# A change to a kernel

A Trainium2 kernel in raw Bass. Each change is traced through the code before it is run; then its result is given, and at the end why.

## The inputs

From the reference program:

~~~python
kernel_name = 'mk_gnn_preln_d2_gnn_r32_623a99'
~~~

The reference program's inputs, by name, type and shape:

~~~text
x: float32 [3125, 64]
src: int32 [103125]
dst: int32 [103125]
edge_attr_64: float32 [103125, 64]
edge_weight: float32 [103125]
L0_gnn_We1: float32 [192, 64]
L0_gnn_be1: float32 [64]
L0_gnn_We2: float32 [64, 64]
L0_gnn_be2: float32 [64]
L0_gnn_We3: float32 [64, 64]
L0_gnn_be3: float32 [64]
L0_gnn_Wn1: float32 [128, 64]
L0_gnn_bn1: float32 [64]
L0_gnn_Wn2: float32 [64, 64]
L0_gnn_bn2: float32 [64]
L0_gnn_Wn3: float32 [64, 64]
L0_gnn_bn3: float32 [64]
L1_gnn_var_u: float32 [64, 8]
L1_gnn_var_c: float32 [8]
L1_gnn_var_w: float32 [8, 64, 64]
L1_gnn_var_b: float32 [64]
~~~

## The kernel

This version passes the check below. Parts that the changes do not touch are left out, as marked.

~~~python
from contextlib import ExitStack
import concourse.bass as bass
from concourse import mybir
F32 = mybir.dt.float32
I32 = mybir.dt.int32
BF16 = mybir.dt.bfloat16
ALU = mybir.AluOpType
ACT = mybir.ActivationFunctionType
AX_X = mybir.AxisListType.X
N = 3125
E = 103125
D = 64
M = 8
P = 125
NB = N // P
NT = E // P
TG = 3
NG = NT // TG
GE = TG * P
PAIRS = NG // 2
TRASH = N
LANES = 128
ROWS = N + 2 * P
IC = 75
NIC = NT // IC
DC = D + 1
ZC = M * D
RB = 4
TURNS = NG // RB
WG = 16
WM = WG * M
PARTS = 3
WP = WG * PARTS
ROUND = 1.5 * 2.0 ** 23
CB = 4
NCH = -(-NB // CB)
CW = CB * P
OB = 7
NOC = -(-NB // OB)
EPS = 1e-5
KEY = 4096.0
LL = 64
HV = D + M
HW = HV + 2 * LL
SHIFTS = TURNS - 2
EP = E // P
def chunk_blocks(c):
    return range(c * CB, min(NB, c * CB + CB))
def chunk_cols(c):
    return c * CW, min(N, c * CW + CW)
def out_blocks(c):
    return c * OB, min(NB, c * OB + OB)
def build_gnn(nc, a, out):
    tA = nc.dram_tensor("table_src", (N, D), F32, kind="Internal").ap()
    tB = nc.dram_tensor("table_dst", (N, D), F32, kind="Internal").ap()
    tU = nc.dram_tensor("table_logit_src", (N, M), F32, kind="Internal").ap()
    tB3 = nc.dram_tensor("table_dst_parts", (N * PARTS, D), BF16, kind="Internal").ap()
    tU3 = nc.dram_tensor("table_logit_src_parts", (N * PARTS, M), BF16, kind="Internal").ap()
    tV = nc.dram_tensor("table_logit_dst", (N, M), F32, kind="Internal").ap()
    tZ = nc.dram_tensor("table_value_dst", (N * M, D), F32, kind="Internal").ap()
    tZrow = tZ.rearrange("(n m) f -> n (m f)", m=M)
    tH = nc.dram_tensor("table_node_and_list", (N, HW), F32, kind="Internal").ap()
    tE = nc.dram_tensor("keys_and_weights", (2 * (E + LL),), F32, kind="Internal").ap()
    tE1 = tE.rearrange("(r c) -> r c", c=1)
    tK = nc.dram_tensor("keys", (E + EP,), F32, kind="Internal").ap()
    sum0 = [nc.dram_tensor(f"sum0_{q}", (ROWS, DC), F32, kind="Internal").ap() for q in range(TG)]
    sum1 = [nc.dram_tensor(f"sum1_{q}", (ROWS, D), F32, kind="Internal").ap() for q in range(TG)]
    with ExitStack() as ctx:
        def sb(name, shape, dt=F32):
            return ctx.enter_context(nc.sbuf_tensor(name, shape, dt))
        def sem(name):
            return ctx.enter_context(nc.semaphore(name))
        bank = [ctx.enter_context(nc.psum_tensor(f"bank{k}", [128, 512], F32)) for k in range(8)]
        ident = sb("ident", [128, 128])
        tri = sb("tri", [P, P])
        ones = sb("ones", [P, P])
        trash = sb("trash", [P, 1])
        w_ab = sb("w_ab", [DC, 2 * D])
        w_ex = sb("w_ex", [128, D])
        w2 = sb("w2", [DC, D])
        w3 = sb("w3", [DC, D])
        wn1h = sb("wn1h", [DC, D])
        wn1a = sb("wn1a", [D, D])
        wn2 = sb("wn2", [DC, D])
        wn3 = sb("wn3", [DC, D])
        w_z = sb("w_z", [DC, M, D])
        w_u = sb("w_u", [DC, 2 * M])
        vb = sb("vb", [P, D])
        eps_col = sb("eps_col", [P, 1])
        iota_g = sb("iota_g", [P, WG])
        part = sb("part", [WP, 1])
        node_of = sb("node_of", [WP, 1])
        no_key = sb("no_key", [1, EP])
        src_i = sb("src_i", [P, NT + RB * TG], I32)
        dst_i = sb("dst_i", [P, NT + RB * TG], I32)
        src_f = sb("src_f", [P, NT])
        dst_f = sb("dst_f", [P, NT])
        wgt = sb("wgt", [P, NT])
        key_back = sb("key_back", [P, NT])
        base_g = sb("base_g", [P, NG])
        base_p = sb("base_p", [WP, NG])
        rel_g = sb("rel_g", [P, NT])
        first_of = sb("first_of", [1, NG], I32)
        span = sb("span", [P, 4])
        flag = sb("flag", [1, 8])
        flag_i = sb("flag_i", [1, 2], I32)
        deg = sb("deg", [P, 2, NB])
        deg_up = sb("deg_up", [P, 2, NB])
        start_i = sb("start_i", [LANES, NB], I32)
        pairs = sb("pairs", [P, SHIFTS + 1])
        proof = sb("proof", [P, 4])
        x = sb("x", [P, NB, D])
        h = sb("h", [P, NB, D])
        hv = sb("hv", [P, NB, HV])
        st = sb("st", [P, 4, NB])
        hT = sb("hT", [DC, N])
        sT = sb("sT", [DC, N])
        nT2 = sb("nT2", [DC, N])
        ab = sb("ab", [P, NB, 2 * D])
        sm = sb("sm", [LANES, TG, NB, DC])
        urow = sb("urow", [P, NB, M])
        sq = ab[:, :, 0:D]
        yT = sT[0:D, :]
        smf = sm[:].rearrange("p q b f -> p (q b f)")
        raw = smf[0:IC, 0:3 * NIC * P].rearrange("p (k c e) -> p k c e", k=3, e=P)
        rawi = ab[0:IC].rearrange("p b f -> p (b f)")[:, 0:2 * NIC * P].bitcast(I32).rearrange(
            "p (k c e) -> p k c e", k=2, e=P)
        KS = smf[0:P, 0:EP + SHIFTS]
        KQ = smf[0:P, EP + SHIFTS:2 * EP + SHIFTS]
        lists = smf[:, 0:NB * 2 * LL].rearrange("p (b f) -> p b f", b=NB)
        X = sb("X", [128, RB, TG, 2 * D])
        XT = sb("XT", [128, RB, GE])
        H1 = sb("H1", [DC, RB, GE])
        H2 = sb("H2", [P, RB, TG, DC])
        KBT = sb("KBT", [WP, RB, GE], I32)
        OT = sb("OT", [WP, RB, GE], BF16)
        BW = sb("BW", [WP, RB, D], BF16)
        OE = sb("OE", [P, RB, TG, WG])
        slot_s = sb("slot_s", [LANES, RB, TG], I32)
        G = sb("G", [LANES, RB, TG, HW])
        UW = sb("UW", [WP, RB, M], BF16)
        EQW = sb("EQW", [P, TG, 2, LL])
        found = sb("found", [P, NT, 2])
        Q = sb("Q", [P, 2, TG, M, WG])
        R = sb("R", [DC, M, RB, WG])
        L = sb("L", [P, RB, TG, M])
        EX = sb("EX", [P, RB, TG, M])
        r4 = sb("r4", [P, 5, TG])
        g_list = G[0:P, :, :, HV:HW].rearrange("p j q (k t) -> p j q k t", t=2)
        Y = sb("Y", [P, 2, TG, D])
        KB = sb("KB", [P, 2, GE], I32)
        S = sb("S", [P, 2, TG, P])
        SL = sb("SL", [P, TG, P])
        dd = sb("dd", [P, 4, TG])
        C = sb("C", [P, 2, TG, DC])
        slot_d = sb("slot_d", [P, 2, TG], I32)
        slot_c = sb("slot_c", [P, 2, TG], I32)
        U = sb("U", [P, 2, TG, M])
        V = sb("V", [P, 2, TG, M])
        Z = sb("Z", [P, 2, TG, ZC])
# ... lines 161 to 171 left out
        x_in = sem("x_in")
        const_ready = sem("const_ready")
        pool_memset = sem("pool_memset")
        dve_step = sem("dve_step")
# ... lines 176 to 211 left out
        g_gather = [sem(f"g_gather{j}") for j in range(RB)]
        f_T, f_XT, f_OT, f_h1, f_H1, f_h2, f_H2, f_OE, f_seg, f_acc, f_KQ = (
            sem(f"f_{n}") for n in ("T", "XT", "OT", "h1", "H1", "h2", "H2", "OE", "seg", "acc", "KQ"))
        u_OT, u_U, u_log, u_max, u_L, u_EX, u_EQ, u_EW, u_found, u_sum, u_den, u_rec, u_scale, u_head, u_OH = (
# ... lines 216 to 230 left out
        FIRST = 4
        HALVES = (("'", range(FIRST)), ('"', range(FIRST, NCH)))
        def blocks_in(chunks):
            return chunk_blocks(chunks[0])[0], chunk_blocks(chunks[-1])[-1] + 1
        class Steps:
            def __init__(self):
                self.n, self.at = 0, {}
            def add(self, *names):
                for name in names:
                    self.n += 1
                    self.at[name] = self.n
        dv, ac, pe_ = Steps(), Steps(), Steps()
        LN = ("mean", "xc", "sq", "var", "rstd", "norm", "relu")
# ... lines 244 to 263 left out
                    *(("x1", c) for c in (k - 2,) if c >= 0))
        for half, chunks in HALVES:
            pe_.add(*(("h'T", c) for c in chunks), ("u", half))
        def done_dve(eng, name):
            eng.wait_ge(dve_step, dv.at[name])
        def done_act(eng, name):
            eng.wait_ge(act_step, ac.at[name])
        def done_pe(eng, name):
            eng.wait_ge(pe_step, pe_.at[name])
        DEPTH = 6
        DEPTH1 = 2 * RB + 1
        def over_groups(eng, body, depth=DEPTH):
            for s in range(2 * RB):
                body(s // RB, s % RB)
            with eng.Fori(2, TURNS) as t:
                for j in range(RB):
                    body(t, j)
            for s in range(TURNS * RB, NG + depth):
                body(s // RB, s % RB)
        def back(step, t, j, k):
            jk = (j - k) % RB
            tk = t + (j - k - jk) // RB
            if not isinstance(t, int) or 0 <= RB * tk + jk < NG:
                step(tk, jk)
        def done(eng, counter, t, j, k=0):
            g = RB * t + j - k
            if not isinstance(t, int) or g >= 0:
                eng.wait_ge(counter, g + 1)
        def turns_done(eng, counter, t, j):
            if not isinstance(t, int) or t > 0:
                eng.wait_ge(counter, t)
        def load_flag(eng):
            eng.wait_ge(flag_ready, 1)
            return eng.value_load(flag_i[0:1, 0:1], min_val=0, max_val=1)
        def load_proof(eng):
            eng.wait_ge(proof_ready, 1)
            return eng.value_load(flag_i[0:1, 1:2], min_val=0, max_val=1)
        edge_in = a["edge_attr_64"]
        nodes = "(b p) f -> p b f"
        CONSTS = 17
        WIN_SPAN = []
        WL = 19
        block = ctx.enter_context(nc.Block())
        @block.sync
        def _(sp):
            sp.dma_start(rawi[:, 0], a["src"].rearrange("(c q p) -> q c p", q=IC, p=P)).then_inc(idx_in, 16)
            sp.dma_start(rawi[:, 1], a["dst"].rearrange("(c q p) -> q c p", q=IC, p=P)).then_inc(idx_in, 16)
            sp.dma_start(raw[:, 2], a["edge_weight"].rearrange("(c q p) -> q c p", q=IC, p=P)).then_inc(idx_in, 16)
            sp.dma_start(x[:], a["x"].rearrange(nodes, p=P)).then_inc(x_in, 16)
            We1 = a["L0_gnn_We1"]
            loads = [
                (w_ex[0:D, :], We1[0:D, :]),
                (w_ab[0:D, 0:D], We1[D:2 * D, :]),
                (w_ab[0:D, D:2 * D], We1[2 * D:3 * D, :]),
                (w_ab[D:DC, 0:D], a["L0_gnn_be1"].unsqueeze(0)),
                (w2[0:D, :], a["L0_gnn_We2"]), (w2[D:DC, :], a["L0_gnn_be2"].unsqueeze(0)),
                (w3[0:D, :], a["L0_gnn_We3"]), (w3[D:DC, :], a["L0_gnn_be3"].unsqueeze(0)),
                (wn1h[0:D, :], a["L0_gnn_Wn1"][0:D, :]), (wn1h[D:DC, :], a["L0_gnn_bn1"].unsqueeze(0)),
                (wn1a[:], a["L0_gnn_Wn1"][D:2 * D, :]),
                (wn2[0:D, :], a["L0_gnn_Wn2"]), (wn2[D:DC, :], a["L0_gnn_bn2"].unsqueeze(0)),
                (wn3[0:D, :], a["L0_gnn_Wn3"]), (wn3[D:DC, :], a["L0_gnn_bn3"].unsqueeze(0)),
                (w_z[0:D], a["L1_gnn_var_w"].rearrange("m c d -> c m d")),
                (w_u[0:D, M:2 * M], a["L1_gnn_var_u"]), (w_u[D:DC, M:2 * M], a["L1_gnn_var_c"].unsqueeze(0)),
                (vb[:], a["L1_gnn_var_b"].partition_broadcast(P)),
            ]
            sp.wait_ge(pool_memset, 1)
            for dst, src in loads:
                sp.dma_start(dst, src).then_inc(weights_in, 16)
            done_act(sp, ("ab", NCH - 1))
            sp.dma_start(tA.rearrange(nodes, p=P), ab[:, :, 0:D]).then_inc(tA_out, 16)
            flag_ = load_flag(sp)
            with sp.If(flag_):
                def rows0w(t, j):
                    g = RB * t + j
                    done(sp, f_T, t, j, RB)
                    sp.dma_start(X[0:P, j, :, 0:D], edge_in[bass.ds(g * GE, GE), :].rearrange("(q p) f -> p q f", p=P)
                                 ).then_inc(x_load[j], 16)
                    done(sp, f_OT, t, j, RB)
                    sp.sem_inc(sp_go, 1)
# ... lines 343 to 351 left out
                sp.wait_ge(b_out, 16)
                over_groups(sp, lambda t, j: back(rows0w, t, j, 0))
            with sp.Else():
                sp.dma_start(tB.rearrange(nodes, p=P), ab[:, :, D:2 * D]).then_inc(table_out, 16)
# ... lines 356 to 358 left out
                def rows0(i, j):
                    g = 2 * i + j
                    sp.wait_ge(pe_g[0], g * PE0 + P0_T)
                    sp.wait_ge(dve_g[0], g * DVE0 + D0_S)
                    sp.dma_start(X[0:P, j, :, 0:D], edge_in[bass.ds(g * GE, GE), :].rearrange("(q p) f -> p q f", p=P)
                                 ).then_inc(rows_in[0][j], 16)
                    sp.dma_start(KB[:, j, :], a["dst"][bass.ds(g * GE, GE)].partition_broadcast(P)
                                 ).then_inc(rows_in[0][j], 16)
# ... lines 367 to 383 left out
            def rows1w(t, j):
                g = RB * t + j
                done(sp, u_OT, t, j, RB)
                sp.sem_inc(sp_go, 1)
                sp.dma_start(KBT[:, j, :], a["dst"][bass.ds(g * GE, GE)].partition_broadcast(WP)
                             ).then_inc(kbt_load[1][j], 16)
                done(sp, u_U, t, j, RB)
                sp.sem_inc(sp_go, 1)
                first = sp.value_load(first_of[0:1, bass.ds(g, 1)], min_val=0, max_val=N - WG)
                sp.dma_start(UW[:, j, :], tU3[bass.ds(first * PARTS, WP), :]).then_inc(uw_load[j], 16)
            sp.wait_ge(u_out, 16)
            over_groups(sp, lambda t, j: back(rows1w, t, j, 0))
            proof_ = load_proof(sp)
            with sp.If(proof_):
# ... lines 398 to 407 left out
                def rows1(i, j):
                    g = 2 * i + j
                    sp.wait_ge(dve_g[1], g * DVE1 + D1_S)
                    sp.dma_start(KB[:, j, :], a["src"][bass.ds(g * GE, GE)].partition_broadcast(P)
                                 ).then_inc(rows_in[1][j], 16)
                with sp.Fori(0, PAIRS) as i:
                    rows1(i, 0)
                    rows1(i, 1)
                rows1(PAIRS, 0)
                for q in range(TG):
                    sp.wait_ge(scat[1][q], 16 * NG)
                for q in range(TG):
                    sp.dma_start(sm[0:P, q, :, 0:D], sum1[q][0:N, :].rearrange(nodes, p=P)).then_inc(sums1_in, 16)
            for c in range(NOC):
                b0, b1 = out_blocks(c)
                sp.wait_ge(y_ready, c + 1)
                sp.dma_start(out[b0 * P:b1 * P, :].rearrange(nodes, p=P), h[:, b0:b1, :]).then_inc(y_out, 16)
            sp.wait_ge(y_out, 16 * NOC)
        @block.gpsimd
        def _(pool):
            pool.memset(w_ab[:], 0.0)
            pool.memset(w_u[:], 0.0).then_inc(pool_memset, 1)
            pool.memset(ident[:], 0.0).then_inc(const_ready, 1)
            pool.wait_ge(const_ready, 1)
            pool.affine_select(out=ident[:], in_=ident[:], compare_op=ALU.not_equal, fill=1.0, base=0,
                               pattern=[[-1, 128]], channel_multiplier=1).then_inc(const_ready, 1)
            pool.wait_ge(const_ready, 2)
            pool.memset(tri[:], 1.0).then_inc(const_ready, 1)
            pool.wait_ge(const_ready, 3)
            pool.affine_select(out=tri[:], in_=tri[:], compare_op=ALU.is_gt, fill=0.0, base=0,
                               pattern=[[-1, P]], channel_multiplier=1).then_inc(const_ready, 1)
            pool.iota(trash[:], [[0, 1]], base=TRASH, channel_multiplier=1,
                      allow_small_or_imprecise_dtypes=True).then_inc(const_ready, 1)
            pool.iota(part[:], [[0, 1]], base=0, channel_multiplier=1,
                      allow_small_or_imprecise_dtypes=True).then_inc(const_ready, 1)
            pool.iota(iota_g[:], [[1, WG]], base=0, channel_multiplier=0,
                      allow_small_or_imprecise_dtypes=True).then_inc(const_ready, 1)
            for n, (what, value) in enumerate((
                    (slot_s[:], 0), (start_i[:], 0),
                    (hT[D:DC, :], 1.0), (H1[D:DC, :, :], 1.0), (H2[:, :, :, D:DC], 1.0),
                    (src_i[:, NT:], 0), (sT[:], 0.0), (nT2[D:DC, :], 1.0),
                    (w_z[D:DC], 0.0), (R[:], 0.0))):
                pool.wait_ge(const_ready, CONSTS - 10 + n)
                pool.memset(what, value).then_inc(const_ready, 1)
            def gathers0w(t, j):
                done(pool, slots_ready[0], t, j)
                pool.sem_inc(pool_go, 1)
                for q in range(TG):
                    pool.indirect_dma_start(X[:, j, q, D:2 * D], None, tA,
                                            bass.IndirectOffsetOnAxis(ap=slot_s[:, j, q:q + 1], axis=0)
                                            ).then_inc(gat_a[0][j], 16)
            def gathers1w(t, j):
                done(pool, slots_ready[1], t, j)
                pool.sem_inc(pool_go, 1)
                for q in range(TG):
                    pool.indirect_dma_start(G[:, j, q, :], None, tH,
                                            bass.IndirectOffsetOnAxis(ap=slot_s[:, j, q:q + 1], axis=0)
                                            ).then_inc(g_gather[j], 16)
            def gathers(l, i, j):
                g = 2 * i + j
                pool.wait_ge((slots_ready[0], slots_g)[l], g + 1)
                pool.sem_inc(pool_go, 1)
                for q in range(TG):
                    to_a = X[0:P, j, q, D:2 * D] if l == 0 else U[:, j, q, :]
                    to_b = Y[:, j, q, :] if l == 0 else Z[:, j, q, :]
                    pool.indirect_dma_start(to_a, None, tA if l == 0 else tU,
                                            bass.IndirectOffsetOnAxis(ap=slot_s[0:P, j, q:q + 1], axis=0)
                                            ).then_inc(gat_a[l][j], 16)
                    pool.indirect_dma_start(to_b, None, tB if l == 0 else tZrow,
                                            bass.IndirectOffsetOnAxis(ap=slot_d[:, j, q:q + 1], axis=0)
                                            ).then_inc(gat_b[l][j], 16)
                    if l == 1:
                        pool.indirect_dma_start(V[:, j, q, :], None, tV,
                                                bass.IndirectOffsetOnAxis(ap=slot_d[:, j, q:q + 1], axis=0)
                                                ).then_inc(gat_b[1][j], 16)
            def scatters(l, i, j):
                g = 2 * i + j
                for q in range(TG):
                    pool.wait_ge(scat[l][q], 16 * g)
                    pool.sem_inc(retired[l], 1)
                pool.wait_ge(dve_g[l], g * (DVE0, DVE1)[l] + (D0_C, D1_C)[l] + 2 * (DVE0, DVE1)[l])
                pool.sem_inc(pool_go, 1)
                for q in range(TG):
                    pool.indirect_dma_start((sum0, sum1)[l][q],
                                            bass.IndirectOffsetOnAxis(ap=slot_c[:, j, q:q + 1], axis=0),
                                            C[:, j, q, 0:(DC, D)[l]], None, compute_op=ALU.add
                                            ).then_inc(scat[l][q], 16)
            def by_pairs(l):
                gathers(l, 0, 0)
                with pool.Fori(0, PAIRS) as i:
                    gathers(l, i, 1)
                    scatters(l, i, 0)
                    gathers(l, i + 1, 0)
                    scatters(l, i, 1)
                scatters(l, PAIRS, 0)
            pool.wait_ge(tA_out, 16)
            flag_ = load_flag(pool)
            with pool.If(flag_):
                over_groups(pool, lambda t, j: back(gathers0w, t, j, 0))
            with pool.Else():
                pool.wait_ge(keys_out, 64)
# ... lines 509 to 522 left out
            pool.wait_ge(hv_out, 32)
            over_groups(pool, lambda t, j: back(gathers1w, t, j, 0))
            proof_ = load_proof(pool)
            with pool.If(proof_):
# ... lines 527 to 536 left out
        def _(act):
            def norm_std(t, b0, b1):
                done_dve(act, ("var", t))
                act.activation(st[:, 2, b0:b1], st[:, 1, b0:b1], ACT.Sqrt, bias=eps_col[:, 0:1], scale=1.0 / D
                               ).then_inc(act_step, 1)
            def slots(l, i, j):
                g = 2 * i + j
                act.copy(slot_s[0:P, j, :], src_i[:, bass.ds(g * TG, TG)])
                act.copy(slot_d[:, j, :], dst_i[:, bass.ds(g * TG, TG)]).then_inc((slots_ready[0], slots_g)[l], 1)
# ... lines 546 to 559 left out
            def group0(i, j):
                g = 2 * i + j
                act.wait_ge(pe_g[0], (g + 2) * PE0 + P0_T)
                act.copy(XT[:, j, :], bank[j % 2][:, 0:GE]).then_inc(act_g[0], 1)
                slots(0, i + 1, j)
                act.wait_ge(pe_g[0], (g + 2) * PE0 + P0_H1)
                act.activation(H1[0:D, j, :], bank[2 + j % 2][0:D, 0:GE], ACT.Relu).then_inc(act_g[0], 1)
                act.wait_ge(pe_g[0], (g + 2) * PE0 + P0_H2)
                act.activation(H2[:, j, :, 0:D], bank[4 + j % 2][0:P, 0:TG * D].rearrange("p (q f) -> p q f", q=TG),
                               ACT.Relu).then_inc(act_g[0], 1)
            act.wait_ge(const_ready, CONSTS)
            done_dve(act, ("turned_f", 5))
            act.sem_inc(act_g[0], 2 * ACT0)
            act.sem_inc(act_g[1], 2 * ACT1)
            def edge_keys():
                act.wait_ge(keys_ready, 1)
                act.copy(key_w[:, :, :, 0], key_raw)
                act.copy(key_w[:, :, :, 1], raw[:, 2]).then_inc(keys_split, 1)
                act.wait_ge(keys_split, 1)
                act.dma_start(tE[0:2 * E].rearrange("(c q p t) -> q c p t", q=IC, p=P, t=2), key_w
                              ).then_inc(keys_out, 16)
                act.dma_start(tK[0:E].rearrange("(c q p) -> q c p", q=IC, p=P), key_raw).then_inc(keys_out, 16)
                act.dma_start(tE[2 * E:].unsqueeze(0), no_key[:, 0:2 * LL]).then_inc(keys_out, 16)
                act.dma_start(tK[E:].unsqueeze(0), no_key[:]).then_inc(keys_out, 16)
            def slots_w(l, t, j):
                act.copy(slot_s[0:P, j, :], src_i[:, bass.ds((RB * t + j) * TG, TG)]).then_inc(slots_ready[l], 1)
            def turned_w(t, j):
                done(act, f_T, t, j)
                done(act, f_h1, t, j, RB)
                act.copy(XT[:, j, :], bank[j % 2][:, 0:GE]).then_inc(f_XT, 1)
                slots_w(0, t + 1, j)
            def hidden1_w(t, j):
                done(act, f_h1, t, j)
                done(act, f_h2, t, j, RB)
                act.activation(H1[0:D, j, :], bank[2 + j % 2][0:D, 0:GE], ACT.Relu).then_inc(f_H1, 1)
            def hidden2_w(t, j):
                done(act, f_h2, t, j)
                done(act, f_seg, t, j, RB)
                act.activation(H2[:, j, :, 0:D], bank[4 + j % 2][0:P, 0:TG * D].rearrange("p (q f) -> p q f", q=TG),
                               ACT.Relu).then_inc(f_H2, 1)
            def body0w(t, j):
                back(turned_w, t, j, 0)
                back(hidden1_w, t, j, 1)
                back(hidden2_w, t, j, 2)
                if isinstance(t, int) and (t, j) == (1, 0):
                    act.wait_ge(keys_out, 64)
                    act.dma_start(KS[:, 0:EP], tK[0:E].rearrange("(p i) -> p i", p=P)).then_inc(keys_in, 16)
                    act.dma_start(KS[:, EP:], tK[EP:EP + E].rearrange("(p i) -> p i", p=P)[:, 0:SHIFTS]
                                  ).then_inc(keys_in, 16)
# ... lines 609 to 614 left out
            with act.Else():
# ... lines 616 to 627 left out
                act.sem_inc(sT_ready, 1)
            def hidden(s, to, from_, c):
                lo, hi = chunk_cols(c)
                done_pe(act, (s, c))
                act.activation(to[0:D, lo:hi], bank[from_ + c % 2][0:D, 0:hi - lo], ACT.Relu).then_inc(act_step, 1)
            for k in range(NCH + 1):
                if k < NCH:
# ... lines 635 to 643 left out
            def group1(i, j):
                g = 2 * i + j
                act.wait_ge(dve_g[1], (g + 2) * DVE1 + D1_SUB)
                act.activation(EX[:, j], L[:, j], ACT.Exp).then_inc(act_g[1], 1)
                act.wait_ge(pe_g[1], (g + 2) * PE1 + P1_C)
                slots(1, i + 1, j)
            def exps_w(t, j):
                done(act, u_L, t, j)
                act.activation(EX[:, j], L[:, j], ACT.Exp).then_inc(u_EX, 1)
            def neighbours_w(t, j):
                done(act, u_agg, t, j)
                slots_w(1, t + 1, j)
                turns_done(act, u_y, t, j)
                act.copy(R[0:D, :, j, :], bank[2 + j % 2][0:D, 0:WM].rearrange("c (m n) -> c m n", m=M)
                         ).then_inc(u_R, 1)
            def body1w(t, j):
                back(exps_w, t, j, 1)
                back(neighbours_w, t, j, 2)
# ... lines 662 to 680 left out
        def _(dve):
            def step(ins):
                ins.then_inc(dve_step, 1)
            windows = [0]
            def win(ins):
                windows[0] += 1
                ins.then_inc(win_dve, 1)
                dve.wait_ge(win_dve, windows[0])
            def layer_norm(t, b0, b1, to):
                xs, hs, sqs = x[:, b0:b1, :], h[:, b0:b1, :], sq[:, b0:b1, :]
                step(dve.tensor_reduce(st[:, 0, b0:b1], xs, AX_X, ALU.add))
# ... lines 692 to 702 left out
                done_dve(dve, ("norm", t))
                step(dve.tensor_scalar(to, hs, 0.0, None, ALU.max))
            dve.memset(eps_col[:], EPS)
            dve.memset(no_key[:], -1.0)
# ... lines 707 to 714 left out
            step(dve.tensor_scalar(w_u[0:D, 0:M], w_u[0:D, M:2 * M], -1.0, None, ALU.mult))
            dve.wait_ge(const_ready, 2)
            step(dve.tensor_copy(w_ex[D:2 * D, :], ident[D:2 * D, D:2 * D]))
            for k in range(6):
# ... lines 719 to 729 left out
            win(dve.tensor_copy(first_of[:], base_g[0:1, :]))
            dve.wait_ge(const_ready, 7)
            win(dve.tensor_scalar(node_of[:], part[:], 1.0 / PARTS, -1.0 / PARTS, ALU.mult, ALU.add))
            win(dve.tensor_scalar(node_of[:], node_of[:], ROUND, None, ALU.add))
# ... lines 734 to 753 left out
            dve.sem_inc(dve_g[1], 2 * DVE1)
            dve.wait_ge(const_ready, CONSTS)
            def equal_rows(l, i, j, keys):
                g = 2 * i + j
# ... lines 758 to 776 left out
            def group0(i, j):
                g = 2 * i + j
                base = (g + 2) * DVE0
                equal_rows(0, i, j, dst_f)
                dve.wait_ge(gat_a[0][j], (i + 1) * 16 * TG)
                dve.wait_ge(gat_b[0][j], (i + 1) * 16 * TG)
                dve.tensor_tensor(X[0:P, j, :, D:2 * D], X[0:P, j, :, D:2 * D], Y[:, j], ALU.add).then_inc(dve_g[0], 1)
                dve.wait_ge(pe_g[0], (g + 2) * PE0 + P0_C)
                dve.tensor_copy(C[:, j], bank[6 + j % 2][0:P, 0:TG * DC].rearrange("p (q f) -> p q f", q=TG)
                                ).then_inc(dve_g[0], 1)
            def window_t(l, t, j):
                dve.wait_ge(kbt_load[l][j], (t + 1) * 16)
                done(dve, (f_h1, u_U)[l], t, j, RB)
                dve.tensor_scalar(OT[:, j, :], KBT[:, j, :], base_p[:, bass.ds(RB * t + j, 1)], None,
                                  ALU.is_equal).then_inc((f_OT, u_OT)[l], 1)
            def window_e(t, j):
                done(dve, f_seg, t, j, RB)
                dve.tensor_tensor(OE[:, j], iota_g[:].unsqueeze(1).to_broadcast([P, TG, WG]),
                                  rel_g[:, bass.ds((RB * t + j) * TG, TG)].unsqueeze(2).to_broadcast([P, TG, WG]),
                                  ALU.is_equal).then_inc(f_OE, 1)
            def add_window(t, j):
                done(dve, f_seg, t, j)
                done(dve, f_acc, t, j, 1)
                first = dve.value_load(first_of[0:1, bass.ds(RB * t + j, 1)], min_val=0, max_val=N - WG)
                to = sT[:, bass.ds(first, WG)]
                dve.tensor_tensor(to, to, bank[6 + j % 2][0:DC, 0:WG], ALU.add).then_inc(f_acc, 1)
            def same_keys(t):
                dve.tensor_tensor(KQ, KS[:, 0:EP], KS[:, bass.ds(t - 1, EP)], ALU.is_equal).then_inc(f_KQ, 1)
            def count_same(t):
                dve.wait_ge(f_KQ, t - 1)
                dve.tensor_reduce(pairs[:, bass.ds(t - 1, 1)], KQ, AX_X, ALU.add)
            def body0w(t, j):
                back(lambda t, j: window_t(0, t, j), t, j, 0)
                if not isinstance(t, int) and j == 1:
                    same_keys(t)
                back(window_e, t, j, 2)
                if not isinstance(t, int) and j == 1:
                    count_same(t)
                back(add_window, t, j, 3)
            flag_ = load_flag(dve)
            with dve.If(flag_):
# ... lines 818 to 830 left out
                for s in range(TURNS * RB, NG + DEPTH):
                    body0w(s // RB, s % RB)
                dve.wait_ge(f_acc, NG)
                dve.sem_inc(sT_ready, 1)
            with dve.Else():
# ... lines 836 to 844 left out
            def on_deg(ins):
                degs[0] += 1
                ins.then_inc(deg_dve, 1)
                dve.wait_ge(deg_dve, degs[0])
# ... lines 849 to 866 left out
            def copy_logits(half, b0, b1):
                done_pe(dve, ("u", half))
                step(dve.tensor_copy(hv[:, b0:b1, D:HV], logits_of[:, b0:b1, 0:M]))
                step(dve.tensor_copy(urow[:, b0:b1, :], logits_of[:, b0:b1, M:2 * M]))
# ... lines 871 to 911 left out
            def split_u(ins, n):
                ins.then_inc(u_split, 1)
                if n < 2 * PARTS - 1:
                    dve.wait_ge(u_split, n)
# ... lines 916 to 922 left out
            def edge_cols(what, t, j):
                return what[:, bass.ds((RB * t + j) * TG, TG)]
            def reverse_edges(t, j):
                dve.wait_ge(g_gather[j], (t + 1) * 16 * TG)
                dve.tensor_tensor(EQW[:, :, 0, :], g_list[:, j, :, :, 0],
                                  edge_cols(key_back, t, j).unsqueeze(2).to_broadcast([P, TG, LL]),
                                  ALU.is_equal).then_inc(u_EQ, 1)
            def reverse_weights(t, j):
                done(dve, u_EQ, t, j)
                dve.tensor_tensor(EQW[:, :, 1, :], EQW[:, :, 0, :], g_list[:, j, :, :, 1], ALU.mult).then_inc(u_EW, 1)
            def reverse_sums(t, j):
                done(dve, u_EW, t, j)
                dve.tensor_reduce(found[:, bass.ds((RB * t + j) * TG, TG), :], EQW[:], AX_X, ALU.add
                                  ).then_inc(u_found, 1)
            def logits(t, j):
                done(dve, u_U, t, j)
                dve.tensor_tensor(L[:, j], G[0:P, j, :, D:HV], bank[4 + j % 2][0:P, 0:TG * M].rearrange(
                    "p (q m) -> p q m", q=TG), ALU.add).then_inc(u_log, 1)
            def logits_max(t, j):
                done(dve, u_log, t, j)
                dve.tensor_reduce(r4[:, 0], L[:, j], AX_X, ALU.max).then_inc(u_max, 1)
            def logits_less_max(t, j):
                done(dve, u_max, t, j)
                dve.tensor_tensor(L[:, j], L[:, j], r4[:, 0].unsqueeze(2).to_broadcast([P, TG, M]),
                                  ALU.subtract).then_inc(u_L, 1)
            def exp_sums(t, j):
                done(dve, u_EX, t, j)
                dve.tensor_reduce(r4[:, 1], EX[:, j], AX_X, ALU.add).then_inc(u_sum, 1)
            def denominators(t, j):
                done(dve, u_sum, t, j)
                dve.scalar_tensor_tensor(out=r4[:, 2], in0=edge_cols(found, t, j)[:, :, 0], scalar=1.0, in1=r4[:, 1],
                                         op0=ALU.max, op1=ALU.mult).then_inc(u_den, 1)
            def inverses(t, j):
                done(dve, u_den, t, j)
                dve.reciprocal(r4[:, 3], r4[:, 2]).then_inc(u_rec, 1)
            def edge_scales(t, j):
                done(dve, u_rec, t, j)
                dve.tensor_tensor(r4[:, 4], r4[:, 3], edge_cols(found, t, j)[:, :, 1], ALU.mult).then_inc(u_scale, 1)
            def head_weights(t, j):
                done(dve, u_scale, t, j)
                dve.tensor_tensor(EX[:, j], EX[:, j], r4[:, 4].unsqueeze(2).to_broadcast([P, TG, M]),
                                  ALU.mult).then_inc(u_head, 1)
            def window_places(t, j):
                dve.tensor_tensor(OE[:, j], iota_g[:].unsqueeze(1).to_broadcast([P, TG, WG]),
                                  edge_cols(rel_g, t, j).unsqueeze(2).to_broadcast([P, TG, WG]),
                                  ALU.is_equal).then_inc(u_OH, 1)
            def window_weights(t, j):
                done(dve, u_head, t, j)
                done(dve, u_OH, t, j)
                done(dve, u_agg, t, j, 2)
                dve.tensor_tensor(Q[:, j % 2], OE[:, j].unsqueeze(2).to_broadcast([P, TG, M, WG]),
                                  EX[:, j].unsqueeze(3).to_broadcast([P, TG, M, WG]), ALU.mult).then_inc(u_Q, 1)
            def add_outputs(t, j):
                dve.wait_ge(u_y, t + 1)
                done(dve, u_acc, t, j, 1)
                first = dve.value_load(first_of[0:1, bass.ds(RB * t + j, 1)], min_val=0, max_val=N - WG)
                to = yT[:, bass.ds(first, WG)]
                dve.tensor_tensor(to, to, bank[6][0:D, j * WG:(j + 1) * WG], ALU.add).then_inc(u_acc, 1)
            proofs = [0]
            def on_proof(ins):
                proofs[0] += 1
                ins.then_inc(proof_dve, 1)
                dve.wait_ge(proof_dve, proofs[0])
            def body1w(t, j):
                back(exp_sums, t, j, 2)
                back(lambda t, j: window_t(1, t, j), t, j, 0)
                back(denominators, t, j, 2)
                back(reverse_edges, t, j, 1)
                back(inverses, t, j, 2)
                back(logits, t, j, 1)
                back(edge_scales, t, j, 2)
                back(reverse_weights, t, j, 1)
                back(head_weights, t, j, 2)
                back(logits_max, t, j, 1)
                back(window_places, t, j, 2)
                back(logits_less_max, t, j, 1)
                back(window_weights, t, j, 2)
                back(reverse_sums, t, j, 1)
                back(add_outputs, t, j, 2 * RB)
            dve.wait_ge(yT_zero, 1)
            over_groups(dve, body1w, DEPTH1)
            dve.wait_ge(u_found, NG)
            on_proof(dve.tensor_reduce(proof[:, 2:3], found[:, :, 0], AX_X, ALU.add))
            on_proof(dve.scalar_tensor_tensor(out=proof[:, 0:1], in0=proof[:, 3:4], scalar=-2.0, in1=proof[:, 2:3],
                                              op0=ALU.mult, op1=ALU.add))
            dve.wait_ge(proof_pe, 1)
            on_proof(dve.tensor_scalar(flag[:, 2:3], bank[0][0:1, 0:1], float(E), None, ALU.is_equal))
            on_proof(dve.tensor_scalar(flag[:, 3:4], bank[0][0:1, 1:2], 0.0, None, ALU.is_le))
            on_proof(dve.tensor_tensor(flag[:, 4:5], flag[:, 2:3], flag[:, 3:4], ALU.mult))
            on_proof(dve.tensor_tensor(flag[:, 5:6], flag[:, 4:5], flag[:, 1:2], ALU.mult))
            dve.wait_ge(u_acc, NG)
            dve.tensor_copy(flag_i[:, 1:2], flag[:, 5:6]).then_inc(proof_ready, 1)
            done_dve(dve, "xb")
            proof_ = load_proof(dve)
            with dve.If(proof_):
                for c in range(NOC):
                    b0, b1 = out_blocks(c)
                    dve.wait_ge(y_pe, c + 1)
                    dve.tensor_tensor(h[:, b0:b1, :], x[:, b0:b1, :], bank[1 + c][0:P, 0:(b1 - b0) * D].rearrange(
                        "p (b f) -> p b f", f=D), ALU.add).then_inc(y_ready, 1)
            with dve.Else():
                with dve.Fori(0, PAIRS) as i:
                    group1(i, 0)
                    group1(i, 1)
                group1(PAIRS, 0)
                dve.wait_ge(sums1_in, 16 * TG)
                dve.tensor_tensor(h[:], sm[0:P, 0, :, 0:D], sm[0:P, 1, :, 0:D], ALU.add).then_inc(sum1_dve, 1)
                dve.wait_ge(sum1_dve, 1)
                dve.tensor_tensor(h[:], h[:], sm[0:P, 2, :, 0:D], ALU.add).then_inc(sum1_dve, 1)
                dve.wait_ge(sum1_dve, 2)
                dve.tensor_tensor(h[:], h[:], x[:], ALU.add).then_inc(sum1_dve, 1)
                dve.wait_ge(sum1_dve, 3)
                dve.sem_inc(y_ready, NOC)
        @block.tensor
        def _(pe):
            def turn_nodes(name, chunks, of):
                for c in chunks:
                    if c >= 2:
                        done_act(pe, (name, c - 2))
                    for n, b in enumerate(chunk_blocks(c)):
                        last = pe.transpose(bank[c % 2][0:D, n * P:(n + 1) * P], of[:, b, 0:D], ident[0:P, 0:P])
                    last.then_inc(pe_step, 1)
            pe.wait_ge(const_ready, 2)
            done_dve(pe, "rawf")
            for k in range(6):
# ... lines 1048 to 1054 left out
            pe.wait_ge(win_dve, 1)
            pe.matmul(bank[2][0:P, 0:NG], ones[0:1, :], dst_f[0:1, 0:NT:TG], start=True, stop=True).then_inc(win_pe, 1)
            pe.wait_ge(const_ready, CONSTS)
            pe.wait_ge(weights_in, 16 * WL)
            done_act(pe, ("hT", NCH - 1))
            for c in range(NCH):
                if c >= 2:
                    done_act(pe, ("ab", c - 2))
                for n, b in enumerate(chunk_blocks(c)):
                    last = pe.matmul(bank[c % 2][0:P, n * 2 * D:(n + 1) * 2 * D], hT[:, b * P:(b + 1) * P], w_ab[:],
                                     start=True, stop=True)
                last.then_inc(pe_step, 1)
            pe.transpose(bank[5][0:D, 0:DC], w3[:], ident[0:DC, 0:DC]).then_inc(pe_step, 1)
            done_act(pe, "w3T")
            pe.matmul(bank[6][0:DC, 0:D], XT[0:D, 0, 0:DC], wn1a[:], start=True, stop=True).then_inc(pe_step, 1)
            pe.wait_ge(win_dve, WIN_SPAN[0])
            pe.transpose(bank[4][0:1, 0:P], span[:, 0:1], ident[0:P, 0:P]).then_inc(win_pe, 1)
            done_act(pe, "w3n")
            pe.sem_inc(pe_g[0], 2 * PE0)
            pe.sem_inc(pe_g[1], 2 * PE1)
            def group0(i, j):
                g = 2 * i + j
                pe.wait_ge(rows_in[0][j], (i + 1) * 32)
                pe.wait_ge(dve_g[0], (g + 2) * DVE0 + D0_SUM)
                for q in range(TG):
                    last = pe.transpose(bank[j % 2][:, q * P:(q + 1) * P], X[0:P, j, q, :], ident[0:P, 0:P])
                last.then_inc(pe_g[0], 1)
                pe.wait_ge(act_g[0], (g + 2) * ACT0 + A0_XT)
                pe.matmul(bank[2 + j % 2][0:D, 0:GE], w_ex[:], XT[:, j, :], start=True, stop=True).then_inc(pe_g[0], 1)
                pe.wait_ge(act_g[0], (g + 2) * ACT0 + A0_H1)
                for q in range(TG):
                    last = pe.matmul(bank[4 + j % 2][0:P, q * D:(q + 1) * D], H1[:, j, q * P:(q + 1) * P], w2[:],
                                     start=True, stop=True)
                last.then_inc(pe_g[0], 1)
                pe.wait_ge(act_g[0], (g + 2) * ACT0 + A0_H2)
                for q in range(TG):
                    last = pe.matmul(bank[6 + j % 2][0:P, q * DC:(q + 1) * DC], S[:, j, q, :], H2[:, j, q, :],
                                     start=True, stop=True)
                last.then_inc(pe_g[0], 1)
            def turn_w(t, j):
                pe.wait_ge(x_load[j], (t + 1) * 16)
                pe.wait_ge(gat_a[0][j], (t + 1) * 16 * TG)
                done(pe, f_XT, t, j, 2)
                for q in range(TG):
                    last = pe.transpose(bank[j % 2][:, q * P:(q + 1) * P], X[0:P, j, q, :], ident[0:P, 0:P])
                last.then_inc(f_T, 1)
            def layer1_w(t, j):
                done(pe, f_OT, t, j)
                pe.wait_ge(bw_load[j], (t + 1) * 16)
                done(pe, f_XT, t, j)
                done(pe, f_H1, t, j, 2)
                pe.matmul(bank[2 + j % 2][0:D, 0:GE], w_ex[:], XT[:, j, :], start=True, stop=False)
                pe.matmul(bank[2 + j % 2][0:D, 0:GE], BW[:, j, :], OT[:, j, :], start=False, stop=True
                          ).then_inc(f_h1, 1)
            def layer2_w(t, j):
                done(pe, f_H1, t, j)
                done(pe, f_H2, t, j, 2)
                for q in range(TG):
                    last = pe.matmul(bank[4 + j % 2][0:P, q * D:(q + 1) * D], H1[:, j, q * P:(q + 1) * P], w2[:],
                                     start=True, stop=True)
                last.then_inc(f_h2, 1)
            def segment_w(t, j):
                done(pe, f_H2, t, j)
                done(pe, f_OE, t, j)
                done(pe, f_acc, t, j, 2)
                for q in range(TG):
                    last = pe.matmul(bank[6 + j % 2][0:DC, 0:WG], H2[:, j, q, :], OE[:, j, q, :],
                                     start=(q == 0), stop=(q == TG - 1))
                last.then_inc(f_seg, 1)
            def body0w(t, j):
                back(turn_w, t, j, 0)
                back(layer1_w, t, j, 1)
                back(layer2_w, t, j, 2)
                back(segment_w, t, j, 3)
            flag_ = load_flag(pe)
            with pe.If(flag_):
                over_groups(pe, body0w)
            with pe.Else():
                with pe.Fori(0, PAIRS) as i:
                    group0(i, 0)
                    group0(i, 1)
                group0(PAIRS, 0)
                pe.wait_ge(sum_dve, 2)
                for c in range(NCH):
                    if c >= 2:
                        pe.wait_ge(sum_act, c - 1)
                    for n, b in enumerate(chunk_blocks(c)):
                        last = pe.transpose(bank[c % 2][0:DC, n * P:(n + 1) * P], sm[0:P, 0, b, :], ident[0:P, 0:P])
                    last.then_inc(sum_pe, 1)
            def degrees():
                for b in range(NB):
                    last = pe.matmul(bank[7][0:P, b:b + 1], sT[:, b * P:(b + 1) * P], ident[0:DC, D:DC],
                                     start=True, stop=True)
                last.then_inc(deg_pe, 1)
            def degree_sums():
                pe.wait_ge(deg_dve, 1)
                pe.matmul(bank[7][0:P, NB:2 * NB], tri[:], deg[:, 0, :], start=True, stop=True)
                pe.matmul(bank[7][0:P, 2 * NB:3 * NB], ones[:], deg[:, 0, :], start=True, stop=True
                          ).then_inc(deg_pe, 1)
            pe.wait_ge(sT_ready, 1)
            for k in range(NCH + 2):
                if k < NCH:
                    c, (lo, hi) = k, chunk_cols(k)
                    if c >= 2:
                        done_act(pe, ("g1", c - 2))
                    pe.matmul(bank[c % 2][0:D, 0:hi - lo], wn1h[:], hT[:, lo:hi], start=True, stop=False)
                    pe.matmul(bank[c % 2][0:D, 0:hi - lo], w3[:], sT[:, lo:hi], start=False, stop=True
                              ).then_inc(pe_step, 1)
                if k == 0:
                    degrees()
                if k == 1:
                    degree_sums()
                if 1 <= k <= NCH:
                    c, (lo, hi) = k - 1, chunk_cols(k - 1)
                    done_act(pe, ("g1", c))
                    if c >= 2:
                        done_act(pe, ("g2", c - 2))
                    pe.matmul(bank[2 + c % 2][0:D, 0:hi - lo], wn2[:], hT[:, lo:hi], start=True, stop=True
                              ).then_inc(pe_step, 1)
                if k >= 2:
# ... lines 1175 to 1178 left out
                    for n, b in enumerate(chunk_blocks(c)):
                        last = pe.matmul(bank[4 + c % 2][0:P, n * D:(n + 1) * D], nT2[:, b * P:(b + 1) * P], wn3[:],
                                         start=True, stop=True)
                    last.then_inc(pe_step, 1)
            for half, chunks in HALVES:
# ... lines 1184 to 1186 left out
                for b in range(*blocks_in(chunks)):
                    last = pe.matmul(bank[6][0:P, b * 2 * M:(b + 1) * 2 * M], hT[:, b * P:(b + 1) * P], w_u[:],
                                     start=True, stop=True)
                last.then_inc(pe_step, 1)
            def group1(i, j):
                g = 2 * i + j
                pe.wait_ge(dve_g[1], (g + 2) * DVE1 + D1_Z)
                for q in range(TG):
                    for m in range(M):
                        last = pe.matmul(bank[6 + j % 2][0:P, q * D:(q + 1) * D], S[:, j, q, :],
                                         Z[:, j, q, m * D:(m + 1) * D], start=(m == 0), stop=(m == M - 1))
                last.then_inc(pe_g[1], 1)
            def logits_w(t, j):
                done(pe, u_OT, t, j)
                pe.wait_ge(uw_load[j], (t + 1) * 16)
                done(pe, u_log, t, j, 2)
                for q in range(TG):
                    last = pe.matmul(bank[4 + j % 2][0:P, q * M:(q + 1) * M], OT[:, j, q * P:(q + 1) * P],
                                     UW[:, j, :], start=True, stop=True)
                last.then_inc(u_U, 1)
            def aggregate_w(t, j):
                done(pe, u_Q, t, j)
                done(pe, u_R, t, j, 2)
                for q in range(TG):
                    last = pe.matmul(bank[2 + j % 2][0:D, 0:WM], G[0:P, j, q, 0:D],
                                     Q[:, j % 2, q].rearrange("p m n -> p (m n)"), start=(q == 0), stop=(q == TG - 1))
                last.then_inc(u_agg, 1)
            def outputs_w(t, j):
                if j < RB - 1 and not (isinstance(t, int) and RB * t + j == NG - 1):
                    return
                done(pe, u_R, t, j)
                if not isinstance(t, int) or t > 0:
                    pe.wait_ge(u_acc, RB * t)
                for m in range(M):
                    last = pe.matmul(bank[6][0:D, 0:RB * WG], w_z[:, m, :], R[:, m].rearrange("c j n -> c (j n)"),
                                     start=(m == 0), stop=(m == M - 1))
                last.then_inc(u_y, 1)
            def body1w(t, j):
                back(logits_w, t, j, 0)
                back(outputs_w, t, j, 3)
                back(aggregate_w, t, j, 2)
            over_groups(pe, body1w, DEPTH1)
            pe.wait_ge(proof_dve, 2)
            pe.matmul(bank[0][0:1, 0:2], ones[:, 0:1], proof[:, 0:2], start=True, stop=True).then_inc(proof_pe, 1)
            proof_ = load_proof(pe)
            with pe.If(proof_):
# ... lines 1233 to 1238 left out
            with pe.Else():
                for b in range(NB):
                    if b >= 2:
                        pe.wait_ge(z_act, b - 1)
                    pe.matmul(bank[2 + b % 2][0:P, :], hT[0:D, b * P:(b + 1) * P],
                              w_z[0:D].rearrange("c m d -> c (m d)"), start=True, stop=True).then_inc(z_pe, 1)
                with pe.Fori(0, PAIRS) as i:
                    group1(i, 0)
                    group1(i, 1)
                group1(PAIRS, 0)
NAMES = ["x", "src", "dst", "edge_attr_64", "edge_weight", "L0_gnn_We1", "L0_gnn_be1", "L0_gnn_We2", "L0_gnn_be2",
         "L0_gnn_We3", "L0_gnn_be3", "L0_gnn_Wn1", "L0_gnn_bn1", "L0_gnn_Wn2", "L0_gnn_bn2", "L0_gnn_Wn3",
         "L0_gnn_bn3", "L1_gnn_var_u", "L1_gnn_var_c", "L1_gnn_var_w", "L1_gnn_var_b"]
def kernel(**inputs):
# ... lines 1253 to 1258 left out
    for name in NAMES:
        v = _np.ascontiguousarray(inputs[name])
        arrays[f"in_{name}"] = v
        aps[name] = nc.dram_tensor(f"in_{name}", v.shape, _mybir.dt.from_np(v.dtype), kind="ExternalInput").ap()
    out = nc.dram_tensor("out_0", (N, D), _mybir.dt.float32, kind="ExternalOutput").ap()
# ... lines 1264 to 1267 left out
~~~

## The check

Each version is built for the chip and then run in the instruction-level simulator with its race detector on. The run must end, and the outputs must be finite and agree with the reference within bounds. A version can fail by a data race, a semaphore race, a deadlock, NaN or inf, wrong values, a read of memory that it has not written, or a refusal by the build. The simulator fills memory that was never written with NaN and refuses most reads of bytes that still belong to an earlier tile.

## Change 1, to the kernel above

~~~diff
--- before.py
+++ after.py
@@ -109,6 +109,7 @@
         start_i = sb("start_i", [LANES, NB], I32)
         pairs = sb("pairs", [P, SHIFTS + 1])
         proof = sb("proof", [P, 4])
+        filler = sb("filler", [128, 384], BF16)
         x = sb("x", [P, NB, D])
         h = sb("h", [P, NB, D])
         hv = sb("hv", [P, NB, HV])
@@ -300,7 +301,7 @@
             return eng.value_load(flag_i[0:1, 1:2], min_val=0, max_val=1)
         edge_in = a["edge_attr_64"]
         nodes = "(b p) f -> p b f"
-        CONSTS = 17
+        CONSTS = 18
         WIN_SPAN = []
         WL = 19
         block = ctx.enter_context(nc.Block())
@@ -446,8 +447,8 @@
                     (slot_s[:], 0), (start_i[:], 0),
                     (hT[D:DC, :], 1.0), (H1[D:DC, :, :], 1.0), (H2[:, :, :, D:DC], 1.0),
                     (src_i[:, NT:], 0), (sT[:], 0.0), (nT2[D:DC, :], 1.0),
-                    (w_z[D:DC], 0.0), (R[:], 0.0))):
-                pool.wait_ge(const_ready, CONSTS - 10 + n)
+                    (w_z[D:DC], 0.0), (R[:], 0.0), (filler[:], 1.0))):
+                pool.wait_ge(const_ready, CONSTS - 11 + n)
                 pool.memset(what, value).then_inc(const_ready, 1)
             def gathers0w(t, j):
                 done(pool, slots_ready[0], t, j)
@@ -984,21 +985,21 @@
                 ins.then_inc(proof_dve, 1)
                 dve.wait_ge(proof_dve, proofs[0])
             def body1w(t, j):
+                back(lambda t, j: window_t(1, t, j), t, j, 0)
+                back(window_places, t, j, 2)
+                back(add_outputs, t, j, 2 * RB)
                 back(exp_sums, t, j, 2)
-                back(lambda t, j: window_t(1, t, j), t, j, 0)
                 back(denominators, t, j, 2)
+                back(inverses, t, j, 2)
+                back(edge_scales, t, j, 2)
+                back(head_weights, t, j, 2)
+                back(window_weights, t, j, 2)
                 back(reverse_edges, t, j, 1)
-                back(inverses, t, j, 2)
                 back(logits, t, j, 1)
-                back(edge_scales, t, j, 2)
                 back(reverse_weights, t, j, 1)
-                back(head_weights, t, j, 2)
                 back(logits_max, t, j, 1)
-                back(window_places, t, j, 2)
+                back(reverse_sums, t, j, 1)
                 back(logits_less_max, t, j, 1)
-                back(window_weights, t, j, 2)
-                back(reverse_sums, t, j, 1)
-                back(add_outputs, t, j, 2 * RB)
             dve.wait_ge(yT_zero, 1)
             over_groups(dve, body1w, DEPTH1)
             dve.wait_ge(u_found, NG)
@@ -1121,11 +1122,17 @@
                     last = pe.matmul(bank[6 + j % 2][0:DC, 0:WG], H2[:, j, q, :], OE[:, j, q, :],
                                      start=(q == 0), stop=(q == TG - 1))
                 last.then_inc(f_seg, 1)
+            def fill(j):
+                pe.matmul(bank[6 + j % 2][:, 128:512], filler[:, 0:128], filler[:], start=True, stop=True)
             def body0w(t, j):
                 back(turn_w, t, j, 0)
+                fill(j)
                 back(layer1_w, t, j, 1)
+                fill(j)
                 back(layer2_w, t, j, 2)
+                fill(j)
                 back(segment_w, t, j, 3)
+                fill(j)
             flag_ = load_flag(pe)
             with pe.If(flag_):
                 over_groups(pe, body0w)
~~~

### Trace

1. The hunks, in order.
- `filler = sb("filler", [128, 384], BF16)` adds 768 bytes per partition.
- `CONSTS` goes from 17 to 18.
- The memset list gains `(filler[:], 1.0)`, and its wait becomes `CONSTS - 11 + n`.
- DVE `body1w` is reordered. It touches EQW, r4, L, EX, OE, OT, Q, found, yT, and the `u_*` semaphores.
- PE layer 0 gains `fill(j)` four times per body. It writes `bank[6 + j % 2][:, 128:512]`, with no wait and no increment.

2. Space. The printed tensors are summed in bytes.
- Constants through `no_key` are 9564.
- The index, weight and base arrays through `proof` bring 36900.
- `x`, `h`, `hv`, `st` bring 57300, and `hT`, `sT`, `nT2` bring 94800.
- `ab`, `sm`, `urow` bring 127900.
- `X` through `OE` bring 159444, and `slot_s` through `r4` bring 183240.
- `Y` through `Z` bring 206604.

With filler the sum is 207372, against about 208 KiB = 212992 usable. That leaves about 5620 bytes before padding. Lines 161 to 171 are left out and may declare more. Nothing printed shows an overflow.

3. Does the count reach 18? Pool increments `const_ready` for the ident memset (1), its select (2), the tri memset (3), its select (4) and three iotas (7). The list now has 11 entries. Entry n=0 waits for 18-11=7, entry 10 waits for 17, and the last increment gives 18. PE runs `pe.wait_ge(const_ready, CONSTS)` before layer 0, so filler is written before `fill` reads it. DVE's `wait_ge(const_ready, 7)` still means all the iotas. The count closes.

4. Is `fill` legal? The stationary operand is 128 by 128 BF16 and the moving one is 128 by 384 BF16. The fp32 output is 384 columns, bytes 512 to 2048 of one bank. It stays in the bank and under 512 columns.

5. Does `start=True` damage a sum? The PSUM page of the Trainium skill says such a matmul clears written-bits over the whole bank in the quadrants it writes. `segment_w` issues its three matmuls (q=0..2) together, the first with `start=(q == 0)`, and no fill falls between them. Data in columns 0:16 is kept. The sums survive.

6. DVE reorder: can it deadlock? Take body g.
- `add_outputs` for group g-8 now comes third and waits `u_y >= t'+1`. `outputs_w` for turn t' is at PE body 4t'+6, and the first add of that turn is at DVE body 4t'+8. It needs `u_R` of group 4t'+3, hence `u_Q` from DVE body 4t'+5, which is earlier.
- `outputs_w` also waits `u_acc >= 4t'`, given by the add of group 4t'-1 at DVE body 4t'+7. Before that add, the body needs `u_U` of group 4t'+3 only, from PE body 4t'+3.
- `exp_sums(g-2)` needs `u_EX`, whose input `u_L(g-2)` comes from DVE body g-1.
- `window_weights(g-2)` needs `u_agg(g-4)`, from PE body g-2.
- At the tail, NG=275 and group 274 is (68,2). Its `outputs_w` is at PE body 277, and its turn's first add (group 272) is at body 280.

No cycle appears.

7. Does the reorder break data?
- `found` for g-2 is written by `reverse_sums` in body g-1. `denominators` reads it in body g after `u_sum`, whose producer follows on the same strict queue.
- EQW is rewritten in body g after `reverse_sums` of body g-1. `exp_sums` waits on an EX that needed `u_L`, and `logits_less_max` now follows `reverse_sums`, so that read is over.
- r4 columns are chained by `u_max`, `u_sum`, `u_den`, `u_rec`, `u_scale`.
- `EX[:, j]` is rewritten for h after `u_L(h)`, body h+1, while its last reader for h-4 sat in body h-2.
- G is regathered after `u_agg(g)`, which implies DVE body g+2.
- `OE[:, j]` is rewritten for h+4 in body h+6, on the same engine, after `window_weights(h+2)` in body h+4 waited for `u_agg(h)`, which implies `u_Q(h)`, so the read for h is over.

The reorder closes.

8. Who else uses banks 6 and 7 in layer 0? `add_window` does: `dve.tensor_tensor(to, to, bank[6 + j % 2][0:DC, 0:WG], ALU.add)`. In PE body g, `segment_w` handles group g-3 and fills target parity g%2. Group g-4 has that same parity; its `segment_w` was in PE body g-1. Does anything make `add_window(g-4)` finish before body g's fills?

9. Take g=8, t=2, j=0. Group 4 was summed into bank 6 in PE body 7. DVE reads bank 6 once `f_seg >= 5`. PE continues with `fill(3)` on bank 7, then `turn_w(8)`, then `fill(0)` on bank 6.
- `turn_w(8)` waits `x_load[0]`, `gat_a[0][0]` and `done(pe, f_XT, t, j, 2)`. None comes from `add_window(4)`.
- `layer1_w(7)` waits `f_OT >= 8`. DVE issues that in body 7 before `add_window(4)`.
- `layer2_w(6)` waits on ACT counters.
- `segment_w(5)` waits `f_OE >= 6` (DVE body 7, ahead of the add) and `done(pe, f_acc, t, j, 2)`, which is `f_acc >= 4`: groups 0 to 3 only.

So all four fills of body 8 are unordered with the read of group 4. Body g in the middle gives the same: `f_acc >= g-4` excludes group g-4. At body 4 the first case occurs: group 0's read of bank 6 against `fill(0)` in body 4. `segment_w(1)` there has a wait of `f_acc >= 0` only.

10. Are disjoint columns enough? The read covers columns 0:16 of partitions 0 to 64, the fill columns 128:512 of all partitions. The PSUM page states that a TensorE write and a VectorE read of one bank and quadrant at once raise `PSUM_COLLISION`, disjoint columns included. Quadrants 0 to 2 are shared. The bytes do not overlap, but the bank does.

11. Is overlap likely in time? After `f_seg` fires, PE has one fill on the other bank and three transposes before the same-bank fill, while DVE must still load `first_of` and start its add. The two windows lie close together in each of about 275 groups.

12. Weighing: counts, legality, written bits and the DVE reorder hold on the printed lines. The fault expected first is the unordered PE write against the DVE read in bank 6 or 7 during layer 0. The remaining doubt is whether the check judges the bank or only the bytes. The values would stay right if only bytes counted.

Verdict before the run: it fails with a data race (chance of passing: 24 in 100).

### Result

The version failed with a data race.

~~~text
PsumBankConflict: PSUM bank conflict (core 0): DVE READ(bank6) and the earlier PE WRITE(bank6) both use PSUM bank 6, partitions 0-31, and nothing orders them: the earlier instruction is PE instruction #145 and engine DVE is only synchronized with PE instructions through #129.
Prior Instruction I-4672 :  PE Matmult out=[dt.float32@bank6_set+128:[[512, 128], [1, 384]]] in=[dt.bfloat16@filler_set:[[384, 128], [1, 384]], dt.bfloat16@filler_set:[[384, 128], [1, 128]]] start_tensor_calc=True stop_tensor_calc=True tile_size=(128, 128) tile_position=(0, 0) 
Current Instruction I-2728 : DVE TensorTensor out=[dt.float32@sT_set:R[DVE_tmp_2731][[3125, 65], [1, 16]]] in=[dt.float32@sT_set:R[DVE_tmp_2731][[3125, 65], [1, 16]], dt.float32@bank6_set:[[512, 65], [1, 16]]] op=AluOpType.add  update:S[f_acc]++1
~~~

## Trying a fix

Steps 8 to 10 found this: I-4672 (PE #145) is a `fill` into bank 6, and I-2728 is `add_window` reading it, synchronized only through #129. PE must wait for that add before the first same-parity `fill`; group `NG` and later must be skipped.

~~~diff
--- before.py
+++ after.py
@@ -1127,4 +1127,5 @@
             def body0w(t, j):
                 back(turn_w, t, j, 0)
+                back(lambda t, j: done(pe, f_acc, t, j), t, j, 4)
                 fill(j)
                 back(layer1_w, t, j, 1)
~~~

Body g now waits for the add of group g-4, the last reader of its bank; the next sum there, group g-2, comes in PE body g+1. That add stands in DVE body g-1 and needs sums only from PE body g-1, so no cycle forms. `back` skips groups past 274, so the tail cannot wait beyond `NG`. Space and counts stay unchanged. A hidden fault in layer 1's reordered body is the main remaining risk. Chance of passing: 88 in 100.

The patched version passed the check.

The run confirms that the added wait removes the conflict and that layer 1's reordered DVE body passes; it was not run on a chip. This cures the fault: all four fills stay in place. It gives up PE's later work of body g beside the add of group g-4. With this wait, the older `done(pe, f_acc, t, j, 2)` in `segment_w` asks for nothing further. The try's claim that no cycle forms leaves out `window_t`, which stands ahead of that add in DVE body g-1 and waits on `kbt_load[0]`; the load behind that wait is not in the printed lines, so on this point the evidence is that the run ended.

## Why change 1 failed

By the PSUM page of the Trainium skill, a TensorE write and a VectorE read must not share a bank and quadrant at one time, even in disjoint columns. Before the change, `segment_w` was the writer of these banks in this loop, and its `done(pe, f_acc, t, j, 2)` stood before its matmuls. On a chip, by that page, an overlap gives status 1004 and mostly wrong read data; not run.

The trace in hindsight. The trace's forecast was right. Steps 8 to 10 decided it.

Step 9 is false in "has a wait of `f_acc >= 0` only". For group 1, `done` computes g = 1 - 2 = -1 and emits no `f_acc` wait, while the waits on `f_H2` and `f_OE` remain.

Step 6 is false in "needs `u_U` of group 4t'+3 only". `window_t` also waits on `kbt_load`, and the add on `u_y`. That load needs the `u_OT` of four groups earlier and, ahead of it on the SP queue, `u_U` waits for still earlier groups, so no cycle follows; the patched version ran to its end.

Step 2 left lines 161 to 171 open; the build did produce instructions. The result settles step 12's doubt: the check does not go by bytes alone, and its message names the bank and partitions 0-31.

To carry over. When an instruction is added that reads or writes a PSUM bank and quadrant that another engine also reads or writes, find the waits that order the two accesses; separate columns in the same bank and quadrant give no protection.
